# A change to a kernel

A Trainium2 kernel in raw Bass. Each change is traced through the code before it is run; then its result is given, and at the end why.

## The inputs

From the reference program:

~~~python
kernel_name = 'mk_gnn_preln_d2_gnn_r8_6b447d'
~~~

The reference program's inputs, by name, type and shape:

~~~text
x: float32 [1250, 512]
src: int32 [40000]
dst: int32 [40000]
edge_type_32: int32 [40000]
edge_weight1: float32 [40000, 1]
L0_gnn_bases: float32 [8, 512, 512]
L0_gnn_w_comp: float32 [32, 8]
L0_gnn_h_bias: float32 [512]
L1_gnn_W: float32 [512, 512]
L1_gnn_b: float32 [512]
~~~

## The kernel

This version passes the check below. Parts that the changes do not touch are left out, as marked.

~~~python
import concourse.bass as bass
from concourse import mybir
from contextlib import ExitStack
import math
def gnn_kernel(nc, x, src, dst, etype, ew, bases, w_comp, h_bias, W1, b1, out):
    f32, bf16, f16 = mybir.dt.float32, mybir.dt.bfloat16, mybir.dt.float16
    i32, u32, u16 = mybir.dt.int32, mybir.dt.uint32, mybir.dt.uint16
    ALU = mybir.AluOpType
    ACT = mybir.ActivationFunctionType
    AX = mybir.AxisListType
    P = 128
    N, D = x.shape
    E = src.shape[0]
    R, NB = w_comp.shape
    FT = D // P
    NT = -(-N // P)
    XROWS = [min(P, N - P * i) for i in range(NT)]
    EP, EC = 125, E // 125
# ... lines 19 to 25 left out
    TN = 64
    HA = NT // 2
    NTI = 2 * NT
# ... lines 29 to 31 left out
    TORDER = [t for p in PORDER for t in sorted(PAIR[p])]
    TROWS = [min(TN, N - TN * t) for t in range(NTI)]
# ... lines 34 to 45 left out
    SLOTS = [-(-int(E * share(i) + 2.0 * math.sqrt(E * share(i) * (1 - share(i)))) // P) for i in TORDER]
    WIN = [min(TN, 3 + math.ceil(1.2 * P * 2 * math.sqrt(N * min(TN * (i + 1), N)) / E)) for i in TORDER]
    S0 = [sum(SLOTS[:r]) for r in range(NTI)]
    SL = sum(SLOTS)
    LAST = [S0[r] + SLOTS[r] - 1 for r in range(NTI)]
# ... lines 51 to 57 left out
    BQ = 4
    BATCHES = [(s, min(BQ, S0[r] + SLOTS[r] - s), r) for r in range(NTI) for s in range(S0[r], S0[r] + SLOTS[r], BQ)]
    BATCH_AT = [n for n, (s, k, r) in enumerate(BATCHES) for _ in range(k)]
    SRING = 3
    WPACK, WBITS, WLOAD = 4, 6, 6
    assert TN <= 1 << WBITS
    VB = 8
    VN = SLP // VB
    NVAL = -(-SL // VB)
    VEARLY = 3
    SLV = NVAL * VB
    rec_d = nc.dram_tensor("edge_records", [E + P, 4], f32, kind="Internal").ap()
    tab0_d = nc.dram_tensor("rows_layer0", [N, ROW], f16, kind="Internal").ap()
    xbase_d = nc.dram_tensor("x_base", [N, D], f32, kind="Internal").ap()
# ... lines 72 to 74 left out
    with ctx:
        def sb(name, shape, dt):
            return ctx.enter_context(nc.sbuf_tensor(name, shape, dt))
        def sem(name):
            return ctx.enter_context(nc.semaphore(name))
        room_b = sb("room_b", [P, (NB + 2) * FT * D], f32)
        base_in = room_b[:, :].rearrange("p (n f o) -> p n f o", f=FT, o=D)
# ... lines 82 to 92 left out
        b1_t = sb("b1_t", [P, D], f32)
        hb_t = sb("hb_t", [P, D], f32)
# ... lines 95 to 102 left out
        wtT = sb("wtT", [P, SLV], f32)
        typ16 = sb("typ16", [P, C0, P], bf16)
# ... lines 105 to 108 left out
        oh_ad = sb("oh_ad", [P, SRING, BQ, HA * WMAX], bf16)
        oh_t = sb("oh_t", [P, 2, VB // 4, P], bf16)
        val_f = sb("val_f", [P, 2, VB, NB], f32)
# ... lines 112 to 117 stand in the diff
        ones_b = ones[:, :].bitcast(bf16).rearrange("p (c k) -> p c k", k=2)[:, :, 1]
        iota_n = sb("iota_n", [P, HA * WMAX + 1], f32)[:, :]
        assert HA * WMAX >= TN
        slot_row = sb("slot_row", [P, P], bf16)
        row_of = sb("row_of", [P, P // 4], bf16)
        band = sb("band", [P, VB // 4, P], bf16)
        masks = sb("masks", [P, 2, BQ, WMAX], bf16)
        column = sb("column", [P, 4], f32)
        part_f, zeros, eps_t, eps0_t = (column[:, k:k + 1] for k in range(4))
# ... lines 127 to 134 left out
        SQ_EW, SQ_WC, SQ_W, SQ_B, SQ_BASE, NSQ = 0, 1, 2, 3, 4, 4 + NB
        sq = sb("sq", [P, NSQ], f32)
# ... lines 137 to 139 left out
        SC_V, SC_W, SC_U, SC_BASE, NSC = range(5)
# ... lines 141 to 144 left out
        scale, unscale = scale_i[:, :].bitcast(f32), unscale_i[:, :].bitcast(f32)
        unscale_x = sb("unscale_x", [P, 1], f32)
        def carve(words, at=0):
            state = [at]
            def take(dt, n):
                a = state[0]
                state[0] += n if dt in (f32, i32, u32) else -(-n // 2)
                assert state[0] <= words.shape[1], (state[0], words.shape)
                return words[:, a:state[0]].bitcast(dt)
            return take
# ... lines 155 to 160 stand in the diff
        oh_lt = take_c(bf16, NTI * EC)[0:EP, :].rearrange("p (r c) -> p r c", c=EC)
        past = take_c(f32, 4)
        t_i = take_z(i32, EC)[0:EP, :]
        ga = take_z(bf16, EC)[0:EP, :]
        iota_i = take_z(i32, P)
        blk_c = take_z(i32, P)
        part_i = take_z(i32, 1)
        blk_i = take_z(i32, 1)
        ident_fac = take_z(bf16, 2 * P).rearrange("p (s c) -> p s c", s=2)
        blk, wc, wbm = take_z(f32, 1), take_z(f32, NB), take_z(f32, 4)
        wblk = take_z(f32, 4 * NB).rearrange("p (t b) -> p t b", b=NB)
# ... lines 172 to 178 left out
        iota_f = take_w(f32, P)
        take_h = carve(x1_t[:, :, :].rearrange("p k d -> p (k d)"))
        e_src, e_dst, e_typ = (take_h(i32, EC)[0:EP, :] for _ in range(3))
        e_wt = carve(h_t[:, :])(f32, EC)[0:EP, :]
        take_h3 = carve(hT_t[:, :, :, :].rearrange("p s f n -> p (s f n)").bitcast(f32))
        e_nxt = take_h3(i32, EC)[0:EP, :]
        viol_s = take_h3(f32, 1)[0:EP, :]
        b_row = sel[:, :, :, :].rearrange("p r k c -> p (r k c)")[0:1, 0:D]
        squares = val[:, :, :].rearrange("p t b -> p (t b)")
        junk = squares[:, SLV * NB - FT * D // 2:].bitcast(bf16)
# ... lines 189 to 192 left out
        viol = take_g(f32, EC)[0:EP, :]
# ... lines 194 to 201 left out
        assert NSAME + SL + 1 < 2 * SLP
        win_c = carve(c_i[:, :, :].rearrange("p k c -> p (k c)"))(f32, SLV)
# ... lines 204 to 210 stand in the diff
        PBANK = [(PB, PB2)[q % 2] for q in range(NT)]
        def table_of(i):
            return table_z[0:XROWS[i], i, :, :] if i < TZ else table_c[0:XROWS[i], i - TZ, :, :]
# ... lines 214 to 239 stand in the diff
            def edge_units(s):
# ... lines 241 to 303 left out
        for q in range(NT):
            at = ends[q] + (0 if any(p == q + 1 for p, _, _ in PROD[ends[q]]) else 1)
            gap = 7 if at < SL - 14 else 1
            STEPS[at].append(("x1", q))
            if q + 1 < NT:
                STEPS[min(at + gap, SL + NV - 3)].append(("turn", q))
                STEPS[min(at + 2 * gap, SL + NV - 2)].append(("proj", q))
        for q in range(NT - 1):
# ... lines 312 to 320 stand in the diff
        s_iota = sem("s_iota")
        s_fill = sem("s_fill")
        s_edst = sem("s_edst")
        s_enxt = sem("s_enxt")
        s_edges = sem("s_edges")
        s_wc = sem("s_wc")
        s_brow = sem("s_brow")
# ... lines 328 to 333 stand in the diff
        s_ident_fac = sem("s_ident_fac")
        s_rec = sem("s_rec")
        s_rec_out = sem("s_rec_out")
        s_xbase = sem("s_xbase")
# ... lines 338 to 343 left out
        s_tr = sem("s_tr")
# ... lines 345 to 349 left out
        s_cols = sem("s_cols")
        s_sq0 = sem("s_sq0")
        s_zero_sq = sem("s_zero_sq")
        s_sqt = [sem("s_sqt0"), sem("s_sqt1")]
        s_sqd = [sem("s_sqd0"), sem("s_sqd1")]
# ... lines 355 to 360 stand in the diff
        s_nmr0 = sem("s_nmr0")
# ... lines 362 to 365 left out
        s_types = sem("s_types")
        s_oht = sem("s_oht")
        s_look = sem("s_look")
        s_band = sem("s_band")
# ... lines 370 to 372 left out
        s_val = sem("s_val")
# ... lines 374 to 386 left out
        s_sqb = sem("s_sqb")
# ... lines 388 to 436 left out
        def shared_free(eng, use):
            n = SHARED.index(use)
            kind, k = SHARED[n - 1] if n else ("first", 0)
            if kind == "types":
                eng.wait_ge(s_oht, k + 1)
            elif kind == "look":
                eng.wait_ge(s_vsum, k + 1)
            elif kind == "turn":
                eng.wait_ge(s_hlo, k + 1)
            elif kind == "proj":
                eng.wait_ge(s_ub, k + 1)
            elif kind == "wt":
                eng.wait_ge(s_wlo, k + 1)
            elif kind == "largest":
                eng.wait_ge(s_sqd[1], 1)
            else:
                eng.wait_ge(s_sqread, 1 if kind == "first" else 2)
# ... lines 454 to 485 left out
        def _(sp):
            for lo, hi in ECUT:
                sp.dma_start(e_dst[lo:hi, :], dst.rearrange("(p c) -> p c", p=EP)[lo:hi, :]).then_inc(s_edst, 16)
            for lo, hi in ECUT:
# ... lines 490 to 495 stand in the diff
            for lo, hi, side in ((0, HA, 0), (HA, NT - 1, 1)):
# ... lines 497 to 508 stand in the diff
                sp.dma_start(tab0_d[P * i:P * i + XROWS[i], 0:2 * D],
# ... lines 510 to 522 stand in the diff
                        sp.dma_start(x_row[p:p + n, :], x[d:d + n, :]).then_inc(s_any_out, 16)
                    sp.wait_ge(s_any_out, 32 * (2 * i + 1))
                    sp.wait_ge(s_any_fin, i + 1)
                    for d, n, p in halves(i):
                        sp.dma_start(xbase_d[d:d + n, :], any_x[p:p + n, i, :]).then_inc(s_any_out, 16)
# ... lines 528 to 532 left out
            def load_x(q):
# ... lines 534 to 541 stand in the diff
                sp.wait_ge(s_x1, q + 1)
# ... lines 543 to 618 left out
        def _(act):
# ... lines 620 to 629 left out
            for t in range(4):
                act.dma_start(wc[R * t:R * (t + 1), :], w_comp[:, :]).then_inc(s_wc, 16)
            act.dma_start(b_row, b1.rearrange("(p d) -> p d", p=1)).then_inc(s_brow, 16)
            act.wait_ge(s_edst, 32)
            a.copy(rec[:, :, 1], e_dst).then_inc(s_rec, 1)
# ... lines 635 to 640 left out
            act.dma_start(rec_d[E:E + P, :], past).then_inc(s_rec_out, 16)
# ... lines 642 to 651 stand in the diff
            for i in range(NT):
                r = XROWS[i]
                a.activation(x_in[0:r, i, :], x_in[0:r, i, :], ACT.Relu, bias=nmr[0:r, i:i + 1],
                             scale=rstd[0:r, i:i + 1]).then_inc(s_h0, 1)
# ... lines 656 to 658 left out
            def val_hi(v):
                act.wait_ge(s_valf, v + 1)
                a.copy(val_parts[:, VB * v:VB * (v + 1), :, 1], val_f[:, v % 2, :, :]).then_inc(s_valhi, 1)
# ... lines 662 to 681 stand in the diff
                with act.Fori(0, EC) as j:
# ... lines 683 to 690 left out
                act.wait_ge(s_any_xi, 1)
# ... lines 692 to 700 stand in the diff
                    act.wait_ge(s_blo, NB)
                act.wait_ge(s_used, LAST[r] + 1)
                for f in range(FT):
                    a.activation(zt[q % 2][:, 0, f, :, TN * h:TN * (h + 1)], zbank(f), ACT.Copy, scale=ZDOWN).then_inc(s_hi, 1)
# ... lines 705 to 708 left out
            def split_base(n):
# ... lines 710 to 713 left out
                a.activation(base_hl[:, n, 0, :, :], base_in[:, n + 2, :, :], ACT.Copy,
                             scale=scale[:, SC_BASE:SC_BASE + 1]).then_inc(s_bhi, 1)
# ... lines 716 to 718 left out
            def normalise(q):
# ... lines 720 to 725 left out
                a.activation(h_t[0:r, :], x1_t[0:r, q % 2, :], ACT.Relu, bias=nmr[0:r, q:q + 1],
                             scale=rstd[0:r, q:q + 1]).then_inc(s_h1, 1)
            def turned(q):
# ... lines 729 to 732 left out
                a.copy(hT_t[:, 0, :, 0:r], PS[:, MB, :].rearrange("p (f n) -> p f n", f=FT)[:, :, 0:r]).then_inc(s_hhi, 1)
            def scaled_u(q):
# ... lines 735 to 740 left out
                a.activation(u_part(i, 0)[0:r, :], u_t[0:r, i, :], ACT.Copy, scale=dis_up[0:r, i:i + 1]).then_inc(s_uhi, 1)
            for s in range(VEND):
                for kind, k in STEPS[s]:
                    if kind == "flush":
# ... lines 745 to 752 stand in the diff
                        split_w(k)
                    elif kind == "x1":
# ... lines 755 to 771 left out
        def _(dve):
            v = nc.vector
            chain = [0]
            def link(ins):
                ins.then_inc(s_link, 1)
                chain[0] += 1
                dve.wait_ge(s_link, chain[0])
# ... lines 779 to 802 left out
            for c in range(C0):
                last = v.tensor_scalar(v3[:, c:c + 1], part_f[:, :], float(P * c), None, ALU.add)
# ... lines 805 to 811 left out
            def moments0(i):
                r = XROWS[i]
                dve.wait_ge(s_xin[i], 16)
                link(v.bn_stats(stats[0:r, :], x_in[0:r, i, :]))
# ... lines 816 to 821 stand in the diff
            v.tensor_copy(d_v[:, 0:1], a_v[:, 0:1])
            link(v.tensor_tensor(d_v[:, 1:NTI], a_v[:, 1:NTI], a_v[:, 0:NTI - 1], ALU.subtract))
            link(v.tensor_tensor(prod, steps, d_v.unsqueeze(1).to_broadcast([P, C0, NTI]), ALU.mult))
# ... lines 825 to 829 left out
                moments0(i)
# ... lines 831 to 843 stand in the diff
            link(v.tensor_scalar(bw_f, win_p, -1.0, float(TN), ALU.mult, ALU.add))
# ... lines 845 to 847 left out
            for c in range(C0):
                v.tensor_scalar(padr[:, c, :, 1], padr[:, c, :, 1], bw_f[:, c:c + 1], None, ALU.subtract).then_inc(s_loc, 1)
            for c in range(C0):
                v.tensor_copy(typ16[:, c, :], padr[:, c, :, 2]).then_inc(s_loc, 1)
            def low(i):
                dve.wait_ge(s_h0hi, i + 1)
                t = table_of(i)
                v.tensor_tensor(t[:, 1, :], x_in[0:XROWS[i], i, :], t[:, 0, :], ALU.subtract).then_inc(s_h0lo, 1)
            def columns_max(n):
                dve.wait_ge(s_sqt[n], 1)
                link(v.tensor_reduce(sq_max[0:NSQ, :], PS[0:NSQ, MB, 0:P], AX.X, ALU.max))
                v.tensor_scalar(sq_diag[0:NSQ, :], ident[0:NSQ, 0:NSQ], sq_max[0:NSQ, :], None, ALU.mult).then_inc(s_sqd[n], 1)
            def columns_read(n):
# ... lines 861 to 883 stand in the diff
            v.tensor_tensor(same[:, 0:NSAME], row_f[:, REP:SL], row_f[:, 0:NSAME], ALU.is_equal)
            low(3)
            dve.wait_ge(s_tr, 1)
# ... lines 887 to 889 left out
            v.tensor_scalar(have, have, -float(E) / P, None, ALU.add).then_inc(s_have, 1)
            low(4)
            low(5)
            dve.wait_ge(s_tr, 2)
            v.tensor_copy(srcs[:, :], PS[:, 2, 0:SLV]).then_inc(s_srcs, 1)
# ... lines 895 to 899 left out
            link(v.tensor_tensor(hops[:, 0:SL], begin[:, 1:SL + 1], gap_max, ALU.subtract))
            link(v.tensor_tensor(hops[:, 0:SL], hops[:, 0:SL], begin[:, 0:SL], ALU.is_gt))
# ... lines 902 to 918 stand in the diff
                link(v.tensor_scalar(he, bd.bitcast(i32), 23, None, ALU.logical_shift_right))
                link(v.tensor_scalar(he, he, 3.0, None, ALU.add))
                link(v.tensor_scalar(he, he, 1, None, ALU.logical_shift_right))
                v.tensor_scalar(sc, he, -1.0, 127.0 + 79.0, ALU.mult, ALU.add)
                link(v.tensor_scalar(us, he, 127.0 - 79.0, None, ALU.add))
                v.tensor_scalar(sc, sc, 23, None, ALU.logical_shift_left)
                link(v.tensor_scalar(us, us, 23, None, ALU.logical_shift_left))
            HH = 1.001 * D
            dve.wait_ge(s_okmm, 1)
            link(v.tensor_scalar(ok3, PS[:, 0, 0:3], 0.0, None, ALU.is_equal))
            link(v.tensor_reduce(ok, ok3, AX.X, ALU.min))
# ... lines 930 to 945 stand in the diff
                    dve.wait_ge(s_look, k - 1)
                v.tensor_scalar(oh_t[:, k % 2, :, :].rearrange("p j e -> p (j e)"), PS[:, MB, 0:VB // 4 * P], rel[:, :], None,
                                ALU.is_equal).then_inc(s_oht, 1)
                if k + 1 < NVAL:
                    slots_band(k + 1)
            def values_full(k):
                dve.wait_ge(s_look, k + 1)
                if k >= 2:
                    dve.wait_ge(s_val, k - 1)
                v.reduce_sum(val_f[:, k % 2, :, :].rearrange("p (j t) b -> p j (t b)", t=4),
                             PS[:, MB, 0:3 * VB * NB].rearrange("p (j s c) -> p j c s", s=3, c=4 * NB), AX.X).then_inc(s_vsum, 1)
                dve.wait_ge(s_vsum, k + 1)
                v.tensor_tensor(val_f[:, k % 2, :, :], val_f[:, k % 2, :, :],
                                wtT[:, VB * k:VB * (k + 1)].unsqueeze(2).to_broadcast([P, VB, NB]),
                                ALU.mult).then_inc(s_valf, 1)
            def values_low(k):
                hi, lo = (val_parts[:, VB * k:VB * (k + 1), :, s] for s in (1, 0))
                dve.wait_ge(s_valhi, k + 1)
                v.tensor_tensor(lo, val_f[:, k % 2, :, :], hi, ALU.subtract).then_inc(s_val, 1)
            def codes(lo, hi):
                at = slice(lo, hi)
                link(v.tensor_scalar(tile_s[:, at], srcs[:, at], P.bit_length() - 1, None, ALU.logical_shift_right))
                link(v.tensor_copy(tile_f[:, at], tile_s[:, at]))
                link(v.tensor_scalar(tile_s[:, at], srcs[:, at], TN.bit_length() - 1, 1, ALU.logical_shift_right, ALU.bitwise_and))
                v.tensor_copy(side_f[:, at], tile_s[:, at])
                link(v.tensor_scalar(code_f[:, at], tile_f[:, at], HA - 0.5, -float(HA), ALU.is_gt, ALU.mult))
                link(v.scalar_tensor_tensor(tile_f[:, at], tile_f[:, at], -float(HA // 2), code_f[:, at], ALU.add, ALU.add))
                link(v.tensor_scalar(side_f[:, at], side_f[:, at], -2.0, 1.0, ALU.mult, ALU.add))
                link(v.tensor_tensor(tile_f[:, at], tile_f[:, at], side_f[:, at], ALU.mult))
                link(v.scalar_tensor_tensor(tile_f[:, at], tile_f[:, at], float(HA // 2), win_c[:, at], ALU.add, ALU.mult))
                link(v.tensor_tensor(code_f[:, at], tile_f[:, at], dloc_f[:, at], ALU.add))
                link(v.tensor_scalar(valid[:, at], valid[:, at], ok, None, ALU.mult))
                v.scalar_tensor_tensor(dloc[:, at], dloc_f[:, at], 1.0, valid[:, at], ALU.add, ALU.mult)
                v.scalar_tensor_tensor(code[:, at], code_f[:, at], 1.0, valid[:, at], ALU.add, ALU.mult).then_inc(s_cols, 1)
            def select(n):
                s, k, r = BATCHES[n]
                w = WIN[r]
                there = n % SRING
                if n >= SRING:
                    before = BATCHES[n - SRING]
                    dve.wait_ge(s_used, before[0] + before[1])
                mask = masks[:, n % 2, 0:k, 0:w]
                if n >= 2:
                    dve.wait_ge(s_sel, n - 1)
                v.tensor_tensor(mask, iota_n[:, 0:w].unsqueeze(1).to_broadcast([P, k, w]),
                                dloc[:, s:s + k].unsqueeze(2).to_broadcast([P, k, w]), ALU.is_equal).then_inc(s_mask, 1)
                v.tensor_tensor(oh_ad[:, there, 0:k, 0:HA * w],
                                iota_n[:, 0:HA * w].unsqueeze(1).to_broadcast([P, k, HA * w]),
                                code[:, s:s + k].unsqueeze(2).to_broadcast([P, k, HA * w]), ALU.is_equal)
                dve.wait_ge(s_mask, n + 1)
# ... lines 996 to 1032 stand in the diff
                with dve.Fori(0, EC) as j:
                    def column(t):
# ... lines 1035 to 1038 left out
                    v.tensor_copy(any_dstf, column(e_dst)).then_inc(s_any_v, 1)
# ... lines 1040 to 1043 left out
                    v.tensor_tensor(any_h, gath[0:EP, 0, 0:D], gath[0:EP, 0, D:2 * D], ALU.add).then_inc(s_any_v, 1)
                    for i in range(NT):
                        for h, t in enumerate(PAIR[i]):
                            there, k = slice(TN * h, TN * (h + 1)), COL[i] // P
                            v.tensor_scalar(any_s[:, i, there], iota_f[0:EP, 0:TN], float(TN * t), any_srcf, ALU.add, ALU.is_equal)
                            last = v.tensor_scalar(any_d[:, k, there], iota_f[0:EP, 0:TN], float(TN * t), any_dstf, ALU.add,
# ... lines 1050 to 1071 left out
                for i in range(NT):
                    r = ROWS[i]
                    dve.wait_ge(s_any_out, 32 * (2 * i + 1))
                    v.tensor_tensor(any_x[0:r, i, :], x_row[0:r, :], any_x[0:r, i, :], ALU.add).then_inc(s_any_fin, 1)
                for i in range(NT):
                    if i:
                        dve.wait_ge(s_any_out, 64 * NT + 32 * i)
                    v.tensor_copy(any_stage, any_c[:, i, :]).then_inc(s_any_fin, 1)
                    dve.wait_ge(s_any_out, 64 * NT + 32 * i + 16)
# ... lines 1081 to 1086 stand in the diff
                    hi, lo = (zt[q % 2][:, s, f, :, TN * h:TN * (h + 1)] for s in range(2))
                    dve.wait_ge(s_hi, FT * r + f + 1)
                    v.scalar_tensor_tensor(lo, zbank(f), ZDOWN, hi, ALU.mult, ALU.subtract).then_inc(s_lo, 1)
# ... lines 1090 to 1095 left out
            def own(r):
# ... lines 1097 to 1100 left out
                at = TN * (i % 2)
# ... lines 1102 to 1158 left out
            def degrees():
# ... lines 1160 to 1164 left out
                v.tensor_scalar(deg_p[:, :], deg[:, :], unscale[:, SC_U:SC_U + 1], None, ALU.mult).then_inc(s_dis, 1)
                dve.wait_ge(s_dis, 1)
            def scaled_u(q):
                i = PORDER[q]
                r = ROWS[i]
# ... lines 1170 to 1177 stand in the diff
                    sent += 1
                for kind, k in STEPS[s]:
# ... lines 1180 to 1183 left out
                    elif kind == "types":
                        one_hot_types(k)
# ... lines 1186 to 1191 stand in the diff
                        scales()
                    elif kind == "bsplit":
# ... lines 1194 to 1217 left out
        def _(pe):
            mm, tr = nc.tensor.matmul, nc.tensor.transpose
            pe.wait_ge(s_ohlt, NTI)
            pe.wait_ge(s_ident, 1)
            for j in range(EC // 20):
                last = mm(PS[:, 0, 0:NTI * 20], ones_b[0:EP, :], oh_lt[:, :, 20 * j:20 * (j + 1)], start=(j == 0),
                          stop=(j == EC // 20 - 1))
            last.then_inc(s_cntmm, 1)
            def columns_of(n):
                tr(PS[0:NSQ, MB, 0:P], sq[:, :], ident[:, :]).then_inc(s_sqt[n], 1)
# ... lines 1228 to 1234 stand in the diff
                mm(PS[0:1, CB, P * c:P * (c + 1)], w_f[:, c:c + 1], ident[:, :], start=True, stop=True)
                last = mm(PS[0:1, PB, P * c:P * (c + 1)], low_f[:, c:c + 1], ident[:, :], start=True, stop=True)
            last.then_inc(s_slotmm, 1)
            for bank, field in ((1, 1), (2, 0), (3, 3)):
                for c in range(C0):
                    last = tr(PS[:, bank, P * c:P * (c + 1)], padr[:, c, :, field], ident[:, :])
                last.then_inc(s_tr, 1)
            largest(0)
            pe.wait_ge(s_have, 2)
# ... lines 1244 to 1265 stand in the diff
                for n in range(NB):
                    pe.wait_ge(s_bin[n], 16)
                with pe.Fori(0, EC) as j:
                    for h in range(2):
# ... lines 1270 to 1274 left out
                        for f in range(FT):
                            last = mm(PS[:, f, :], any_h[:, P * f:P * (f + 1)], any_sel.rearrange("p b n -> p (b n)"),
# ... lines 1277 to 1292 left out
                    for i in range(NT):
# ... lines 1294 to 1296 left out
                        for k in range(3):
                            n = min(D, N - D * k)
                            last = mm(PS[:, k, 0:n], any_s[:, i, :], any_d.rearrange("p a d -> p (a d)")[:, D * k:D * k + n],
                                      start=True, stop=True)
                        last.then_inc(s_any_c, 1)
                    pe.wait_ge(s_any_xa, j * NT + NT)
                    pe.nop(nofuse=True)
# ... lines 1304 to 1309 stand in the diff
                k = min(WLOAD, LAST[TILE_AT[s]] // WPACK + 1 - lo)
# ... lines 1311 to 1363 left out
            def turn(q):
# ... lines 1365 to 1367 left out
                for f in range(FT):
                    last = tr(PS[:, MB, P * f:P * f + r], h_t[0:r, P * f:P * (f + 1)], ident[0:r, 0:r])
                last.then_inc(s_htr, 1)
            def project(q):
# ... lines 1372 to 1376 left out
                for f in range(FT):
                    for s, t in ((0, 0), (0, 1), (1, 0)):
                        last = mm(PS[0:r, MB, :], hT_t[:, s, f, 0:r], w1t[:, t, f, :],
                                  start=(f == s == t == 0), stop=(f == FT - 1 and s == 1))
# ... lines 1381 to 1386 stand in the diff
            slot_windows(0)
            wide = []
            for s in range(VEND):
# ... lines 1390 to 1392 left out
                for kind, k in STEPS[s]:
                    if kind == "types":
                        types(k)
                    elif kind == "look":
# ... lines 1397 to 1403 stand in the diff
                    elif kind == "wt":
                        turn_w(k)
                    elif kind == "turn":
# ... lines 1407 to 1461 left out
def kernel(**inputs):
# ... lines 1463 to 1468 left out
    for name in _INS:
        a = _np.ascontiguousarray(inputs[name])
        arrays[f"in_{name}_dram"] = a
        args.append(nc.dram_tensor(f"in_{name}_dram", a.shape, _mybir.dt.from_np(a.dtype), kind="ExternalInput").ap())
    shape = inputs["x"].shape
    args.append(nc.dram_tensor("out_0_dram", shape, _mybir.dt.float32, kind="ExternalOutput").ap())
# ... lines 1475 to 1477 left out
~~~

## The check

Each version is built for the chip and then run in the instruction-level simulator with its race detector on. The run must end, and the outputs must be finite and agree with the reference within bounds. A version can fail by a data race, a semaphore race, a deadlock, NaN or inf, wrong values, a read of memory that it has not written, or a refusal by the build. The simulator fills memory that was never written with NaN and refuses most reads of bytes that still belong to an earlier tile. The race detector takes semaphore waits and drains, with what follows from them, as order. Queue order serves between TensorE's matmuls and transposes, except in the row-tile case below; on another engine it does not order a compute instruction's write after an earlier compute instruction's read, whatever the distance. It also counts as data races, when nothing orders them, two engines on one PSUM bank and 32-partition quadrant, reads included; two matmuls from different row tiles of one tiling mode into one bank and quadrant; and two Pool instructions in which different Q7 cores both read or both write the same 16 partitions, the cores being counted from each operand's start partition. A wait on an engine's compute instruction covers its earlier compute instructions. Most reads of SBUF or PSUM bytes last written under another tensor's name are refused, padding included.

## Change 1, to the kernel above

~~~diff
--- before.py
+++ after.py
@@ -112,6 +112,7 @@
         c_i = sb("c_i", [P, 2, HA * TN], i32)
         wparts = sb("wparts", [P, 3, 4 * NB], bf16)
         rel = sb("rel", [P, 1], f32)
+        ok = sb("ok", [P, 1], f32)[:, :]
         ident = sb("ident", [P, P], f32)
         ident_b = ident[:, :].bitcast(bf16).rearrange("p (c k) -> p c k", k=2)[:, :, 1]
         ones = sb("ones", [P, P], f32)
@@ -155,6 +156,7 @@
         take_z, take_u, take_c = carve(zt_words[0]), carve(u_t[:, :, :].rearrange("p t d -> p (t d)")), carve(room_c[:, :])
         x_in = take_u(f32, NT * D).rearrange("p (t d) -> p t d", d=D)
         w_in = u_t[:, 0:FT, :]
+        w_early = room_b[:, FT * D:2 * FT * D].rearrange("p (c i) -> p c i", c=FT)
         TZ = 5
         table_z = take_z(f16, TZ * 2 * D).rearrange("p (t s d) -> p t s d", s=2, d=D)
         table_c = take_c(f16, (NT - TZ) * 2 * D).rearrange("p (t s d) -> p t s d", s=2, d=D)
@@ -204,7 +206,6 @@
         dloc_f, valid = carve(hb_t[:, :])(f32, SLV), carve(b1_t[:, :])(f32, SLV)
         code_f = take_z(f32, SLV)
         have, ok3 = take_z(f32, 1), take_z(f32, 3)
-        ok = take_z(f32, 1)
         pack_f = take_z(f32, SLP // WPACK)[0:1, :]
         PS = ctx.enter_context(nc.psum_tensor("PS", [P, 8, D], f32))
         CB, PB, MB, PB2 = 4, 5, 6, 7
@@ -214,26 +215,30 @@
         def zbank(f):
             return PS[:, f, :].rearrange("p (b n) -> p b n", n=TN)
         NV = 20
-        BEARLY = 5
+        BEARLY = 4
         STEPS = [[] for _ in range(SL + NV)]
         PROD = [[] for _ in range(SL + NV)]
         NM = 3 * NB * FT
-        SQ_SETUP, SC_AT, BS_AT, WT_AT = BEARLY, 7, 10, 38
+        SQ_SETUP, SC_AT, WT_AT = BEARLY, 9, 54
+        BS_AT = [14, 17, 20, 26, 29, 33, 40, 44]
+        SQ_AT = {4: 0, 5: 1, 6: 3, 7: 6}
+        CFIRST, CODES_AT = VEARLY * VB, 4
         for r in range(NTI):
             STEPS[LAST[r]].append(("flush", r))
             STEPS[LAST[r] + (3 if r + 1 < NTI else 1)].append(("own", r))
         for n in range(NB):
-            STEPS[BS_AT + 3 * n].append(("bsplit", n))
+            STEPS[BS_AT[n]].append(("bsplit", n))
         for n in range(SQ_SETUP, NB):
-            STEPS[n - SQ_SETUP].append(("sqb", n))
-        STEPS[NB - SQ_SETUP].append(("sqw", 0))
+            STEPS[SQ_AT[n]].append(("sqb", n))
+        STEPS[CODES_AT].append(("codes", 0))
         STEPS[SC_AT].append(("largest", 0))
         STEPS[SC_AT + 1].append(("scale", 0))
         for f in range(FT):
             STEPS[WT_AT + f].append(("wt", f))
-        for v in range(VEARLY, NVAL):
-            STEPS[VB * v - 23].append(("types", v))
-            STEPS[VB * v - 18].append(("look", v))
+        for v in range(1, NVAL):
+            at = max(VB * v - 23, 3 * (v - 1))
+            STEPS[at].append(("types", v))
+            STEPS[max(VB * v - 18, at + 2)].append(("look", v))
         STEPS[SL + 1].append(("deg", 0))
         def place_products():
             GATHER, LAND, FREE, READY, RESERVE, FIRST = 5.8, 12.0, 14.0, 15.0, 14, 26
@@ -312,9 +317,7 @@
             done = [s for s, ss in enumerate(STEPS) if ("proj", q) in ss][0]
             STEPS[max(SL + 2 + q // 3, done)].append(("usplit", q))
         VEND = max(s for s, ss in enumerate(STEPS) if ss or PROD[s]) + 1
-        SHARED = []
-        for v in range(VEARLY):
-            SHARED += [("types", v), ("look", v)]
+        SHARED = [("types", 0), ("look", 0)]
         for ss in STEPS:
             SHARED += [k for k in ss if k[0] in ("types", "look", "turn", "proj", "wt", "largest", "scale")]
         SHARED += [("turn", NT - 1), ("proj", NT - 1)]
@@ -328,6 +331,7 @@
         s_xin = [sem(f"s_xin{i}") for i in range(NT)]
         s_bin = [sem(f"s_bin{n}") for n in range(NB)]
         s_win = sem("s_win")
+        s_win2 = sem("s_win2")
         s_bias = sem("s_bias")
         s_link = sem("s_link")
         s_ident = sem("s_ident")
@@ -355,6 +359,8 @@
         s_sqall = [sem("s_sqall0"), sem("s_sqall1")]
         s_sqread = sem("s_sqread")
         s_scaled = sem("s_scaled")
+        s_scale_v = sem("s_scale_v")
+        s_wtT = sem("s_wtT")
         s_wparts = sem("s_wparts")
         s_stat0 = sem("s_stat0")
         s_sd0 = sem("s_sd0")
@@ -490,6 +496,7 @@
                 sp.dma_start(e_typ[lo:hi, :], etype.rearrange("(p c) -> p c", p=EP)[lo:hi, :]).then_inc(s_edges, 16)
             for i in range(NT):
                 sp.dma_start(x_in[0:XROWS[i], i, :], x[P * i:P * i + XROWS[i], :]).then_inc(s_xin[i], 16)
+            sp.dma_start(w_early, W1.rearrange("(c p) i -> p c i", p=P)).then_inc(s_win, 16)
             def load_base(n):
                 sp.dma_start(base_in[:, n + 2, :, :], bases[n, :, :].rearrange("(f p) o -> p f o", p=P)).then_inc(s_bin[n], 16)
             sp.wait_ge(s_ident_fac, 4)
@@ -497,12 +504,8 @@
                 sp.dma_start(tab0_d[P * lo:P * hi, 2 * D:ROW].rearrange("(t p) c -> p t c", p=P).bitcast(bf16),
                              ident_fac[:, side, :].unsqueeze(1).to_broadcast([P, hi - lo, P])).then_inc(s_tab0, 16)
             sp.dma_start(tab0_d[P * (NT - 1):N, 2 * D:ROW].bitcast(bf16), ident_fac[0:XROWS[NT - 1], 1, :]).then_inc(s_tab0, 16)
-            for i in range(NT):
-                sp.wait_ge(s_xin[i], 16)
-                sp.dma_start(xbase_d[P * i:P * i + XROWS[i], :], x_in[0:XROWS[i], i, :]).then_inc(s_xbase, 16)
-            load_base(0)
             sp.wait_ge(s_padr, 16 * C0)
-            for n in range(1, BEARLY):
+            for n in range(BEARLY):
                 load_base(n)
             for i in range(NT):
                 sp.wait_ge(s_h0lo, i + 1)
@@ -510,13 +513,11 @@
                              table_of(i).rearrange("p s d -> p (s d)")).then_inc(s_tab0, 16)
             for n in range(BEARLY, NB):
                 load_base(n)
-            sp.wait_ge(s_cols, 2)
-            sp.dma_start(hb_t[:, :], h_bias.rearrange("(p d) -> p d", p=1).to_broadcast([P, D])).then_inc(s_bias, 16)
-            sp.dma_start(b1_t[:, :], b1.rearrange("(p d) -> p d", p=1).to_broadcast([P, D])).then_inc(s_bias, 16)
+            sp.dma_start(xbase_d[:, :], x[:, :]).then_inc(s_xbase, 16)
             sp.wait_ge(s_flag, 1)
             any_order = sp.value_load(flag[0:1, 0:1], min_val=0, max_val=1)
             with sp.If(any_order > 0):
-                sp.wait_ge(s_xbase, 16 * NT)
+                sp.wait_ge(s_xbase, 16)
                 sp.wait_ge(s_any_xi, 1)
                 for i in range(NT):
                     for d, n, p in halves(i):
@@ -534,8 +535,11 @@
                 for d, n, p in halves(PORDER[q]):
                     sp.dma_start(x1_t[p:p + n, q % 2, :], xbase_d[d:d + n, :]).then_inc(s_xb[q % 2], 16)
             sp.wait_ge(s_tab0, 16 * (NT + 3))
-            sp.dma_start(w_in, W1.rearrange("(c p) i -> p c i", p=P)).then_inc(s_win, 16)
-            sp.wait_ge(s_xbase, 16 * NT)
+            sp.dma_start(w_in, W1.rearrange("(c p) i -> p c i", p=P)).then_inc(s_win2, 16)
+            sp.wait_ge(s_cols, 2)
+            sp.dma_start(hb_t[:, :], h_bias.rearrange("(p d) -> p d", p=1).to_broadcast([P, D])).then_inc(s_bias, 16)
+            sp.dma_start(b1_t[:, :], b1.rearrange("(p d) -> p d", p=1).to_broadcast([P, D])).then_inc(s_bias, 16)
+            sp.wait_ge(s_xbase, 16)
             load_x(0)
             load_x(1)
             for q in range(NT - 1):
@@ -642,10 +646,12 @@
             act.wait_ge(s_zero_sq, 1)
             act.wait_ge(s_brow, 16)
             a.activation(squares[0:1, 0:D], b_row, ACT.Square, accum_out=sq[0:1, SQ_B:SQ_B + 1]).then_inc(s_sq0, 1)
+            act.wait_ge(s_win, 16)
+            a.activation(junk, w_early.rearrange("p c i -> p (c i)"), ACT.Square,
+                         accum_out=sq[:, SQ_W:SQ_W + 1]).then_inc(s_sq0, 1)
             act.wait_ge(s_stat0, 1)
             a.activation(rstd[:, :], mv[:, :, 1], ACT.Sqrt, bias=eps0_t[:, :], scale=HUP ** -2).then_inc(s_sd0, 1)
             act.wait_ge(s_nmr0, 1)
-            act.wait_ge(s_xbase, 16 * NT)
             def high(i):
                 act.wait_ge(s_h0, i + 1)
                 a.copy(table_of(i)[:, 0, :], x_in[0:XROWS[i], i, :]).then_inc(s_h0hi, 1)
@@ -662,20 +668,17 @@
             def clear(bank, done):
                 a.copy(PS[:, bank, :], zeros[:, 0:1].to_broadcast([P, D])).then_inc(done, 1)
             def squares_of(n):
-                if n < NB:
-                    act.wait_ge(s_bin[n], 16)
-                    t, k = base_in[:, n + 2, :, :].rearrange("p f o -> p (f o)"), SQ_BASE + n
-                else:
-                    act.wait_ge(s_win, 16)
-                    t, k = w_in.rearrange("p c i -> p (c i)"), SQ_W
+                act.wait_ge(s_bin[n], 16)
                 if n:
                     act.wait_ge(s_sqb, n)
-                a.activation(junk, t, ACT.Square, accum_out=sq[:, k:k + 1]).then_inc(s_sqb, 1)
+                a.activation(junk, base_in[:, n + 2, :, :].rearrange("p f o -> p (f o)"), ACT.Square,
+                             accum_out=sq[:, SQ_BASE + n:SQ_BASE + n + 1]).then_inc(s_sqb, 1)
             act.wait_ge(s_sqt[0], 1)
             for n in range(SQ_SETUP):
                 squares_of(n)
-            for v in range(VEARLY):
-                val_hi(v)
+            act.wait_ge(s_scale_v, 1)
+            act.wait_ge(s_tr, 3)
+            a.activation(wtT[:, :], PS[:, 3, 0:SLV], ACT.Copy, scale=scale[:, SC_V:SC_V + 1]).then_inc(s_wtT, 1)
             act.wait_ge(s_flag, 1)
             any_order = act.value_load(flag[0:1, 0:1], min_val=0, max_val=1)
             with act.If(any_order > 0):
@@ -692,9 +695,12 @@
                 for bank in range(FT + 1):
                     clear(bank, s_any_zero)
                 act.wait_ge(s_any_out, 96 * NT)
+            val_hi(0)
             def flush(r):
                 i, q, h = TORDER[r], r // 2, TORDER[r] % 2
                 n, at = TROWS[i], tile_col(i)
+                if r == 0:
+                    act.wait_ge(s_cols, 2)
                 if r % 2 == 0 and q >= 2:
                     act.wait_ge(s_prod, q - 1)
                 if r == 2:
@@ -745,8 +751,8 @@
                         flush(k)
                     elif kind == "look":
                         val_hi(k)
-                    elif kind in ("sqb", "sqw"):
-                        squares_of(k if kind == "sqb" else NB)
+                    elif kind == "sqb":
+                        squares_of(k)
                     elif kind == "bsplit":
                         split_base(k)
                     elif kind == "wt":
@@ -816,6 +822,20 @@
                 link(v.bn_aggr(mv[0:r, i, :], stats[0:r, :]))
             moments0(0)
             moments0(1)
+            link(v.tensor_scalar(blk_i, part_i, R.bit_length() - 1, None, ALU.logical_shift_right))
+            link(v.tensor_copy(blk, blk_i))
+            dve.wait_ge(s_wc, 64)
+            link(v.scalar_tensor_tensor(rel[:, :], blk, -float(R), part_f[:, :], ALU.mult, ALU.add))
+            link(v.tensor_scalar(wbm, iota_f[:, 0:4], blk, None, ALU.is_equal))
+            link(v.tensor_tensor(wblk, wc.unsqueeze(1).to_broadcast([P, 4, NB]),
+                                 wbm.unsqueeze(2).to_broadcast([P, 4, NB]), ALU.mult))
+            for s in range(3):
+                part = wparts[:, s, :].rearrange("p (t b) -> p t b", b=NB)
+                if s < 2:
+                    link(v.tensor_copy(part, wblk))
+                    link(v.tensor_tensor(wblk, wblk, part, ALU.subtract))
+                else:
+                    v.tensor_copy(part, wblk).then_inc(s_wparts, 1)
             dve.wait_ge(s_cntmm, 1)
             link(v.reduce_sum(cnt_v, PS[:, 0, 0:NTI * 20].rearrange("p (r c) -> p r c", c=20), AX.X))
             link(v.scalar_tensor_tensor(a_v, start_v, -float(P), cnt_v, ALU.mult, ALU.add))
@@ -831,13 +851,24 @@
             v.memset(stats[:, :], 0.0).then_inc(s_stat0, 1)
             dve.wait_ge(s_edges, 96)
             v.tensor_reduce(sq[0:EP, SQ_EW:SQ_EW + 1], e_wt, AX.X, ALU.max, apply_absolute_value=True)
-            dve.wait_ge(s_wc, 64)
             v.tensor_reduce(sq[:, SQ_WC:SQ_WC + 1], wc, AX.X, ALU.max, apply_absolute_value=True).then_inc(s_sq0, 1)
             dve.wait_ge(s_sd0, 1)
             link(v.reciprocal(rstd[:, :], rstd[:, :]))
             v.scalar_tensor_tensor(nmr[:, :], mv[:, :, 0], -1.0, rstd[:, :], ALU.mult, ALU.mult).then_inc(s_nmr0, 1)
-            link(v.tensor_scalar(blk_i, part_i, R.bit_length() - 1, None, ALU.logical_shift_right))
-            link(v.tensor_copy(blk, blk_i))
+            def slots_band(k):
+                if k:
+                    dve.wait_ge(s_types, k)
+                at = 2 * k % (P // 4)
+                v.tensor_tensor(band[:, :, :], slot_row[:, :].unsqueeze(1).to_broadcast([P, VB // 4, P]),
+                                row_of[:, at:at + VB // 4].unsqueeze(2).to_broadcast([P, VB // 4, P]), ALU.is_equal).then_inc(s_band, 1)
+            link(v.tensor_scalar(blk_c, iota_i, R.bit_length() - 1, None, ALU.logical_shift_right))
+            v.tensor_copy(slot_row[:, :], blk_c)
+            link(v.scalar_tensor_tensor(row_of[:, :], iota_f[:, 0:P // 4], -4.0, part_f[:, :].to_broadcast([P, P // 4]),
+                                        ALU.mult, ALU.add))
+            slots_band(0)
+            dve.wait_ge(s_enxt, 48)
+            link(v.tensor_tensor(viol, e_dst, e_nxt, ALU.is_gt))
+            v.reduce_sum(viol_s, viol, AX.X)
             dve.wait_ge(s_padr, 16 * C0)
             v.tensor_copy(low_f, padr[:, :, 0, 1])
             link(v.tensor_tensor(w_f, padr[:, :, 0, 1], base_p, ALU.subtract))
@@ -861,23 +892,9 @@
                 dve.wait_ge(s_sqall[n], 1)
                 v.tensor_copy(sq_all[:, :], PS[:, MB, 0:NSQ]).then_inc(s_sqread, 1)
                 dve.wait_ge(s_sqread, n + 1)
-            def slots_band(k):
-                if k:
-                    dve.wait_ge(s_types, k)
-                at = 2 * k % (P // 4)
-                v.tensor_tensor(band[:, :, :], slot_row[:, :].unsqueeze(1).to_broadcast([P, VB // 4, P]),
-                                row_of[:, at:at + VB // 4].unsqueeze(2).to_broadcast([P, VB // 4, P]), ALU.is_equal).then_inc(s_band, 1)
             low(0)
-            link(v.tensor_scalar(blk_c, iota_i, R.bit_length() - 1, None, ALU.logical_shift_right))
-            v.tensor_copy(slot_row[:, :], blk_c)
-            link(v.scalar_tensor_tensor(row_of[:, :], iota_f[:, 0:P // 4], -4.0, part_f[:, :].to_broadcast([P, P // 4]),
-                                        ALU.mult, ALU.add))
-            slots_band(0)
             low(1)
             columns_max(0)
-            dve.wait_ge(s_enxt, 48)
-            link(v.tensor_tensor(viol, e_dst, e_nxt, ALU.is_gt))
-            v.reduce_sum(viol_s, viol, AX.X)
             dve.wait_ge(s_slotmm, 1)
             low(2)
             link(v.tensor_copy(row_f, PS[0:1, PB, 0:SLP]))
@@ -902,17 +919,6 @@
             v.reduce_sum(bad, same[:, 0:NSAME + SL + 1], AX.X).then_inc(s_have, 1)
             for i in range(8, NT):
                 low(i)
-            link(v.scalar_tensor_tensor(rel[:, :], blk, -float(R), part_f[:, :], ALU.mult, ALU.add))
-            link(v.tensor_scalar(wbm, iota_f[:, 0:4], blk, None, ALU.is_equal))
-            link(v.tensor_tensor(wblk, wc.unsqueeze(1).to_broadcast([P, 4, NB]),
-                                 wbm.unsqueeze(2).to_broadcast([P, 4, NB]), ALU.mult))
-            for s in range(3):
-                part = wparts[:, s, :].rearrange("p (t b) -> p t b", b=NB)
-                if s < 2:
-                    link(v.tensor_copy(part, wblk))
-                    link(v.tensor_tensor(wblk, wblk, part, ALU.subtract))
-                else:
-                    v.tensor_copy(part, wblk).then_inc(s_wparts, 1)
             def powers(lo, hi):
                 bd, he, sc, us = (t[:, lo:hi] for t in (bound, half_e, scale_i, unscale_i))
                 link(v.tensor_scalar(bd, bd, 1e-36, 1e36, ALU.max, ALU.min))
@@ -930,16 +936,14 @@
             v.tensor_scalar(flag[0:1, :], ok[0:1, :], -1.0, 1.0, ALU.mult, ALU.add).then_inc(s_flag, 1)
             columns_read(0)
             link(v.tensor_scalar(sq_max[:, :], sq_all[:, SQ_EW:SQ_EW + 1], sq_all[:, SQ_WC:SQ_WC + 1], None, ALU.mult))
-            dve.wait_ge(s_tr, 3)
-            v.tensor_copy(wtT[:, :], PS[:, 3, 0:SLV])
             link(v.tensor_tensor(bound[:, SC_V:SC_V + 1], sq_max[:, :], sq_max[:, :], ALU.mult))
+            powers(SC_V, SC_V + 1)
+            v.tensor_copy(unscale_x[:, :], unscale[:, SC_V:SC_V + 1]).then_inc(s_scale_v, 1)
             begins = PS[0:1, CB, 0:SLP].rearrange("p (g k) -> p g k", k=WPACK)
             link(v.tensor_copy(pack_f, begins[:, :, WPACK - 1]))
             for k in reversed(range(WPACK - 1)):
                 there = pack_f if k else slots[0:1, :]
                 link(v.scalar_tensor_tensor(there, pack_f, float(1 << WBITS), begins[:, :, k], ALU.mult, ALU.add))
-            powers(SC_V, SC_V + 1)
-            link(v.tensor_scalar(wtT[:, :], wtT[:, :], scale[:, SC_V:SC_V + 1], None, ALU.mult))
             def one_hot_types(k):
                 dve.wait_ge(s_types, k + 1)
                 if k >= 2:
@@ -996,37 +1000,12 @@
                 v.tensor_tensor(sel[:, there, 0:k, 0:NB * w].rearrange("p k (b d) -> p k b d", b=NB),
                                 mask.unsqueeze(2).to_broadcast([P, k, NB, w]),
                                 val[:, s:s + k, :].unsqueeze(3).to_broadcast([P, k, NB, w]), ALU.mult).then_inc(s_sel, 1)
-            CFIRST = 2 * VB
-            assert sum(BATCHES[SRING - 1][0:2]) <= CFIRST
-            one_hot_types(0)
-            codes(0, CFIRST)
-            values_full(0)
-            one_hot_types(1)
-            values_low(0)
-            dve.wait_ge(s_cols, 1)
-            sent = 0
-            while sum(BATCHES[sent][0:2]) <= VB:
-                dve.wait_ge(s_val, 1)
-                select(sent)
-                sent += 1
-            values_full(1)
-            one_hot_types(2)
-            values_low(1)
-            while sent < SRING:
-                dve.wait_ge(s_val, 2)
-                select(sent)
-                sent += 1
-            values_full(2)
-            codes(CFIRST, SLV)
-            values_low(2)
-            dve.wait_ge(s_cols, 2)
             dve.wait_ge(s_flag, 1)
             any_order = dve.value_load(flag[0:1, 0:1], min_val=0, max_val=1)
             with dve.If(any_order > 0):
                 for h in range(2):
                     v.tensor_scalar(any_own[:, h:h + 1], part_f[:, :], 1.0 - TN * h, None, ALU.add)
                 dve.wait_ge(s_tab0, 16 * (NT + 3))
-                dve.wait_ge(s_val, VEARLY)
                 v.memset(any_c, 0)
                 v.memset(any_x[:, :, :], 0.0).then_inc(s_any_m, 1)
                 dve.wait_ge(s_any_m, 1)
@@ -1081,6 +1060,17 @@
                     dve.wait_ge(s_any_fin, NT + 2 * i + 1)
                     v.tensor_tensor(any_stage, any_c[:, i, :], any_stage, ALU.subtract).then_inc(s_any_fin, 1)
                 dve.wait_ge(s_any_out, 96 * NT)
+            one_hot_types(0)
+            codes(0, CFIRST)
+            dve.wait_ge(s_wtT, 1)
+            values_full(0)
+            values_low(0)
+            dve.wait_ge(s_cols, 1)
+            dve.wait_ge(s_val, 1)
+            sent = 0
+            while sum(BATCHES[sent][0:2]) <= VB:
+                select(sent)
+                sent += 1
             def flush(r):
                 i, q, h = TORDER[r], r // 2, TORDER[r] % 2
                 for f in range(FT):
@@ -1170,8 +1160,9 @@
                 dve.wait_ge(s_uhi, q + 1)
                 v.scalar_tensor_tensor(u_part(i, 1)[0:r, :], u_t[0:r, i, :], dis_up[0:r, i:i + 1], u_part(i, 0)[0:r, :],
                                        ALU.mult, ALU.subtract).then_inc(s_uev, 1)
+            looked, coded = 1, CFIRST
             for s in range(VEND):
-                while (sent < len(BATCHES) and BATCHES[sent][0] <= s + 8
+                while (sent < len(BATCHES) and BATCHES[sent][0] <= s + 8 and sum(BATCHES[sent][0:2]) <= min(VB * looked, coded)
                        and (sent < SRING or sum(BATCHES[sent - SRING][0:2]) - 1 <= s)):
                     dve.wait_ge(s_val, min(NVAL, (BATCHES[sent][0] + BATCHES[sent][1] - 1) // VB + 1))
                     select(sent)
@@ -1186,6 +1177,11 @@
                     elif kind == "look":
                         values_full(k)
                         values_low(k)
+                        looked = k + 1
+                    elif kind == "codes":
+                        codes(CFIRST, SLV)
+                        dve.wait_ge(s_cols, 2)
+                        coded = SLV
                     elif kind == "largest":
                         columns_max(1)
                     elif kind == "scale":
@@ -1228,7 +1224,7 @@
             def largest(n):
                 pe.wait_ge(s_sqd[n], 1)
                 mm(PS[:, MB, 0:NSQ], ones[0:NSQ, :], sq_diag[0:NSQ, :], start=True, stop=True).then_inc(s_sqall[n], 1)
-            pe.wait_ge(s_sq0, 2)
+            pe.wait_ge(s_sq0, 3)
             columns_of(0)
             pe.wait_ge(s_loc, 2 * C0)
             for c in range(C0):
@@ -1244,22 +1240,6 @@
             mm(PS[:, 0, 0:1], ones[:, :], have, start=True, stop=True)
             mm(PS[:, 0, 1:2], ones[0:EP, :], viol_s, start=True, stop=True)
             mm(PS[:, 0, 2:3], ones[0:1, :], bad, start=True, stop=True).then_inc(s_okmm, 1)
-            def types(k):
-                shared_free(pe, ("types", k))
-                pe.wait_ge(s_band, k + 1)
-                for j in range(VB // 4):
-                    last = mm(PS[:, MB, P * j:P * (j + 1)], band[:, j, :], typ16[:, VB * k // P, :], start=True, stop=True)
-                last.then_inc(s_types, 1)
-            def look(k):
-                shared_free(pe, ("look", k))
-                for j in range(VB // 4):
-                    last = mm(PS[:, MB, 12 * NB * j:12 * NB * (j + 1)], oh_t[:, k % 2, j, :],
-                              wparts[:, :, :].rearrange("p s c -> p (s c)"), start=True, stop=True)
-                last.then_inc(s_look, 1)
-            pe.wait_ge(s_wparts, 1)
-            for k in range(VEARLY):
-                types(k)
-                look(k)
             pe.wait_ge(s_flag, 1)
             any_order = pe.value_load(flag[0:1, 0:1], min_val=0, max_val=1)
             with pe.If(any_order > 0):
@@ -1304,6 +1284,21 @@
                     pe.wait_ge(s_any_ca, j * NT + NT)
                     pe.nop(nofuse=True)
                 pe.wait_ge(s_any_zero, FT + 1)
+            def types(k):
+                shared_free(pe, ("types", k))
+                pe.wait_ge(s_band, k + 1)
+                for j in range(VB // 4):
+                    last = mm(PS[:, MB, P * j:P * (j + 1)], band[:, j, :], typ16[:, VB * k // P, :], start=True, stop=True)
+                last.then_inc(s_types, 1)
+            def look(k):
+                shared_free(pe, ("look", k))
+                for j in range(VB // 4):
+                    last = mm(PS[:, MB, 12 * NB * j:12 * NB * (j + 1)], oh_t[:, k % 2, j, :],
+                              wparts[:, :, :].rearrange("p s c -> p (s c)"), start=True, stop=True)
+                last.then_inc(s_look, 1)
+            pe.wait_ge(s_wparts, 1)
+            types(0)
+            look(0)
             window = {}
             def slot_windows(s):
                 lo = s // WPACK
@@ -1381,6 +1376,8 @@
                 last.then_inc(s_u, 1)
             def turn_w(f):
                 shared_free(pe, ("wt", f))
+                if f == 0:
+                    pe.wait_ge(s_win2, 16)
                 for c in range(FT):
                     last = tr(PS[:, MB, P * c:P * (c + 1)], w_in[:, c, P * f:P * (f + 1)], ident[:, :])
                 last.then_inc(s_wtr, 1)
@@ -1397,7 +1394,7 @@
                         look(k)
                     elif kind == "largest":
                         shared_free(pe, ("largest", 0))
-                        pe.wait_ge(s_sqb, NB + 1)
+                        pe.wait_ge(s_sqb, NB)
                         columns_of(1)
                     elif kind == "scale":
                         largest(1)
~~~

### Trace

1. Hunks in order.
- `ok` leaves `take_z` for its own tensor. `w_early` views room_b words FT*D..2*FT*D. BEARLY is 4. BS_AT becomes a list, SQ_AT a map, and WT_AT is 54. A "codes" step is added and "sqw" dropped. types/look v=1,2 move into STEPS. SHARED begins with types 0, look 0.
- New semaphores: s_win2, s_scale_v, s_wtT.
- SP: W1 loads early into `w_early`, xbase is one DRAM copy, the bias loads move after the `w_in` load.
- ACT: squares of W early, wtT from bank 3, `val_hi(0)`, an s_cols wait at flush 0.
- DVE: the wparts, band and viol blocks move up, wtT work is removed, the any-order branch moves before the first values, and selection is gated by `looked` and `coded`.
- PE: s_sq0 wait 3, types/look after the branch, s_win2 wait, s_sqb wait NB.

2. s_sq0 count. Increments: `b_row` square (ACT), `w_early` square (ACT), SQ_WC reduce (DVE). That makes 3, and PE waits 3. The `w_early` square waits `s_win, 16`, one DMA that SP issues before its first printed wait in that stretch, s_ident_fac. No cycle arises. sq is zeroed behind s_zero_sq, which ACT waits for first.

3. Are the `w_early` bytes safe? base_in[:, n + 2] uses room_b blocks 2..NB+1, so block 1 is outside every base load. The name is room_b for both writer and reader. base_hl probably shares this room, but its definition is left out. Its writes come at bsplit, step 14 onward, after the PE and DVE chain through s_sq0, so a write into block 1 there follows the read. Any earlier user of block 1 stands in omitted lines.

4. junk is the last FT*D/2 words of `squares`. The new ACT write of it follows the `squares[0:1, 0:D]` write with only the `s_win` wait between, which does not cover that write. Do they overlap? With a bank of D = 512 words, FT = 4 and NB = 8, junk starts at 8*SLV - 1024, so they are disjoint if SLV is at least 192. SLV is not printed. Both are writes on one in-order engine and neither is read. The stated detector rule refuses a write after a read on queue order; it does not say this of two writes. This stays a small open risk. The next junk write, `squares_of(0)`, follows `act.wait_ge(s_sqt[0], 1)`, which PE raises only after s_sq0 reaches 3, so that one is ordered.

5. junk against val. The late squares fall at steps 0, 1, 3, 6 (n = 4..7). Values written by step 7 are v = 0, 1, 2, that is 24 slots. The earlier version also had slots 0..23 written before its late squares, so the same first slots must stay clear of junk. v = 3 comes at step 8, after the last square on ACT's queue, and DVE's low part waits s_valhi.

6. STEPS by hand. v=1: at = max(-15, 0) = 0, look 2. v=2: 3, look 5. v=3: 6, look 8. v=4: 9, look 14. v=5: 17, look 22. With largest at 9 and scale at 10, types 4 now sits between them on bank MB. types(4) follows "largest", so `eng.wait_ge(s_sqd[1], 1)`: DVE has read the transpose. Scale follows types 4: `s_oht` 5. look(4) follows scale: s_sqread 2. DVE runs the same list, columns_max(1), one_hot_types(4), then scale, so each wait is met by an earlier entry.

7. The start of the shared bank. types(0) waits s_sqread 1 from `columns_read(0)`. look(0) waits s_oht 1. types(1) at step 0 waits s_vsum 1 and s_band 2; `slots_band(1)` is inside one_hot_types(0) and `values_full(0)` precedes the loop. PE's `slots` are linked before one_hot_types(0), so look(0)'s wait also covers them.

8. Selection. Before the loop, batches ending within 8 slots are sent, usually two. Step 2 sets looked = 2 and step 3 sends slots 8..11. A fourth batch waits s_used for batch 0, which PE finishes at step 3 before that step's types. looked = 3 at step 5 covers 16..23. Slots 24 and up need coded, set at step 4, and look 3 at step 8; slots 32..39 follow at step 14. In the later steps look v at 8v-18 leads its slots by 18. No slot runs out.

9. Delayed codes read code_f (take_z), dloc_f (hb_t), valid (b1_t) and win_c (c_i). ACT's zt write is held by `if r == 0: act.wait_ge(s_cols, 2)`. The bias DMAs wait s_cols 2. Could flush 0 come before the "codes" entry of step 4 and lock against DVE? That needs LAST[0] at most 4. TORDER takes the lower, seemingly denser tile first; PORDER is left out, so this is likely but unproved. c_i's later writers are unseen.

10. wtT. ACT reads bank 3 after `s_tr, 3` and scale after s_scale_v. The s_scale_v copy follows links that cover both shifts. DVE reads wtT after `dve.wait_ge(s_wtT, 1)`, before val and sel, so the z matmuls into bank 3 come after ACT's read. In the taken any-order branch, PE could reach bank 3 only after DVE work; that path is mostly omitted.

11. xbase. `x_in` is rewritten in place by Relu; the removed s_xbase wait guarded the old DMA read. The copy now reads x itself, so the wait has no remaining purpose. Readers of xbase_d wait 16, matching the single DMA.

12. s_win2 and `w_in`. The load comes after s_tab0 16*(NT+3), hence after every low() read of x_in. PE waits s_win2 16 before the transposes, and the w_in squares are gone, so nothing else waits on s_win.

13. Moved DVE blocks. wparts needs wc (`s_wc, 64`, now before both uses), blk (linked) and part_f, iota_f. viol waits s_enxt 48 before its read; whether take_g's room is free that early is left out. `unscale_x` gets one extra write of a written column, harmless.

14. bsplit at 14..44 against products from step 26, and wt at 54 against the first proj: place_products is left out. Products through base 7 at 44 would put x1 near 47 or later and proj 14 steps on, past 54. No printed line contradicts this.

15. Weighing. No certain fault appears. Open risks are the unordered double write of junk, hidden overlays, and placement deadlock. The riskiest new access is ACT's read of PSUM bank 3 for wtT, closed by `dve.wait_ge(s_wtT, 1)` ahead of values_full(0). The forecast is a pass.

Verdict before the run: it passes the check (chance of passing: 66 in 100).

### Result

The version failed with a data race.

~~~text
PsumBankConflict: PSUM bank conflict (core 0): PE WRITE(PS) and the earlier DVE READ(PS) both use PSUM bank 6, partitions 0-31, and nothing orders them: the earlier instruction is DVE instruction #214 and engine PE is only synchronized with DVE instructions through #213.
Prior Instruction I-3085 : DVE TensorScalarPtr wait:S[s_look]>=3 out=[dt.bfloat16@oh_t_set:[[512, 128], [1, 256]]] in=[dt.float32@PS_set+3072:[[4096, 128], [1, 256]], dt.float32@rel_set:[[1, 128], [1, 1]]] op0=AluOpType.is_equal reverse0=False op1=AluOpType.bypass reverse1=False apply_transpose=False is_tensor_scalar_addr=False is_scalar_tensor_tensor=False is_tensor_tensor_scan=False negate_second_output=False  update:S[s_oht]++1
Current Instruction I-5607 :  PE Matmult wait:S[s_sqd1]>=1 out=[dt.float32@PS_set+3072:[[4096, 128], [1, 12]]] in=[dt.float32@sq_diag_set:[[12, 12], [1, 12]], dt.float32@ones_set:[[128, 12], [1, 128]]] start_tensor_calc=True stop_tensor_calc=True tile_size=(32, 128) tile_position=(0, 0)  update:S[s_sqall1]++1
~~~

## Trying a fix

The race is a PE write of 12 columns (NSQ) to PS bank 6 (MB), in partitions 0-31, against a DVE read. The PE matmul waits only for `s_sqd1` 1, so it is `largest(1)`. The DVE instruction waits `s_look` 3, which is `k - 1` in `one_hot_types(4)`. In the changed STEPS loop, v = 4 gives `max(VB * v - 23, 3 * (v - 1))` = 9. That puts types 4 after "largest" at `SC_AT` = 9 and before "scale" at 10. SHARED lists that order, but the PE's "scale" branch never calls `shared_free`. Step 6 counted on `s_oht` 5 there, yet no printed line waits for it before `largest(1)`. A repair can supply that wait. `shared_free(pe, ("scale", 0))` derives it from SHARED and keeps the placement; `types`, `look`, "largest" and "wt" already make such a call.

~~~diff
--- before.py
+++ after.py
@@ -1398,4 +1398,5 @@
                         columns_of(1)
                     elif kind == "scale":
+                        shared_free(pe, ("scale", 0))
                         largest(1)
                     elif kind == "wt":
~~~

The PE now waits `s_oht` 5 before `largest(1)`, so the read by `one_hot_types(4)` is ordered. DVE reaches that read at step 9, needing only types 4 and `s_look` 3, both earlier on the PE, so no cycle arises. `look(4)` still waits `s_sqread` 2 and has `oh_t` covered by the new wait. The patch adds no semaphore or storage. The remaining risk is a later fault in left-out placement, overlays or bank users that the first fault hid. Chance of passing: 80 in 100.

The patched version deadlocked.

~~~text
DeadlockException: Deadlock detected!
simulate(): machine quiescent with 12 timeline(s) still parked — deadlock:
  Core 0: DVE waits for ACT, ACT waits for DVE.
  The program has branches, so an instruction said to be still to come may never run.
  Core 0: DVE is stuck at I-3257 (TensorScalarPtr, kernel.py:1079): s_hi (Sem186) is 8 and must be >= 9. ACT I-2087 (Activation, kernel.py:710) would add 1, but comes 1 instruction after I-2086, where ACT is stuck; 71 more instructions would add to it.
  Core 0: ACT is stuck at I-2086 (EventSemaphore, just before kernel.py:710): s_blo (Sem197) is 6 and must be >= 8. DVE I-3291 (TensorScalarPtr, kernel.py:1112) would add 1, but comes 19 instructions after I-3257, where DVE is stuck; 1 more instruction would add to it.
[cut]
~~~

### A second try, on top of the first

The PSUM message is gone, and a deadlock it hid now shows. DVE wants `s_hi` 9, which is `FT * r + f + 1` for FT = 4, r = 2, f = 0. ACT, in flush 2, waits for `s_blo` 8, the printed `act.wait_ge(s_blo, NB)`, and has 6. The change's `BS_AT` puts the last two splits at 40 and 44. ACT has passed split 5 at 33, and flush entries are appended first, so `LAST[2]` is at least 34 and at most 40. DVE reaches its missing splits only after the flush. That wait should stay: `zt[1]` likely reuses the last two blocks of `room_b`, where bases 6 and 7 lie. The repair must finish all splits before flush 2. Splits 5, 6 and 7 at 31, 32 and 33 do that and leave the first five alone.

~~~diff
--- before.py
+++ after.py
@@ -221,5 +221,5 @@
         NM = 3 * NB * FT
         SQ_SETUP, SC_AT, WT_AT = BEARLY, 9, 54
-        BS_AT = [14, 17, 20, 26, 29, 33, 40, 44]
+        BS_AT = [14, 17, 20, 26, 29, 31, 32, 33]
         SQ_AT = {4: 0, 5: 1, 6: 3, 7: 6}
         CFIRST, CODES_AT = VEARLY * VB, 4
~~~

All eight splits now precede `LAST[2]`, so ACT and DVE finish them in the same order and flush 2 finds `s_blo` at 8. No split moves later, so a product that waits for its base can only be helped. The late squares end at step 6 and the scales at 10, before every split. No semaphore or storage is added. The main risk is `WT_AT` = 54 against the first projection, whose placement is left out, besides hidden overlays. Chance of passing: 77 in 100.

The patched version passed the check.

The pass confirms the two lines together: "scale" now waits for the bank's last reader, and all splits precede flush 2. Both faults are cured; given up are the late places of the last three splits. "in partitions 0-31" is the message's conflict range; the write's `[4096, 128]` covers 128 partitions. That `zt[1]` reuses `room_b` remains a guess. The run did not test `WT_AT` = 54 separately, and the patched version was not run on a chip.

## Why change 1 failed

The deciding rule is the check's: two unordered engines on one PSUM bank and quadrant conflict. Before the change "largest" stood at step 7, "scale" at 8 and types 4 at 9, so `s_sqd[1]` covered the last reader of the bank.

The Trainium skill's PSUM page says such a pair, when the two accesses happen at the same time, raises PSUM_COLLISION and the reader mostly gets wrong data, and an early write would also replace types not yet read. On a chip the results could come out wrong (not run).

The second fault follows from in-order queues: an increment that another engine waits for must not stand behind an instruction that needs that engine's later work. Before the change the last split was at 10 + 3 * 7 = 31, ahead of flush 2.

The trace in hindsight. Step 6 went wrong. It wrote "Scale follows types 4: `s_oht` 5", taking for granted that the scale entry calls `shared_free`. The neighbouring "largest" branch does call it, so the contrast was on the page. Step 15's "No certain fault appears" was therefore wrong too.

The step numbers in step 6 recount correctly. Its closing test, that each wait is met by an earlier entry, examines deadlock and not whether the needed wait exists.

Step 14 weighed the splits at 14..44 only against the products and found that no printed line contradicts them. The printed `if r == 2:` and `act.wait_ge(s_blo, NB)` in flush called for a comparison with `LAST[2]`. Its value needs left-out lines, so the deadlock could be named as a risk but not proved. Step 15 did list a placement deadlock in general. Step 4's two junk writes were not what either message reported.

To carry over. When a change reorders users of one shared PSUM bank, read for each user the wait it really executes and compare it with the last access that another engine now makes before it, read or write. An entry in an order list is not a wait. When it moves work later, look also for every wait whose count includes that work.
